# A change to a kernel

A Trainium2 kernel in raw Bass. Each change is traced through the code before it is run; then its result is given, and at the end why.

## The inputs

From the reference program:

~~~python
kernel_name = 'mk_conv_attn_hybrid_d2_conv_nchw128_r2_6cfd5d'
~~~

The reference program's inputs, by name, type and shape:

~~~text
x: float32 [2, 64, 32, 32]
L0_conv_Wq: float32 [64, 64]
L0_conv_bq: float32 [64]
L0_conv_Wk: float32 [64, 64]
L0_conv_bk: float32 [64]
L0_conv_Wv: float32 [64, 64]
L0_conv_bv: float32 [64]
L0_conv_Wo: float32 [64, 64]
L0_conv_bo: float32 [64]
L0_conv_gn_w: float32 [64]
L0_conv_gn_b: float32 [64]
L1_attn_v_matrix: float32 [4, 8, 1, 64, 64]
L1_attn_q_matrix: float32 [4, 8, 1, 64, 64]
L1_ffn_router_w: float32 [64, 8]
L1_ffn_router_b: float32 [8]
L1_ffn_expert_w: float32 [8, 64, 64]
L1_ffn_expert_b: float32 [8, 64]
~~~

## The kernel

This version passes the check below. Parts that the changes do not touch are left out, as marked.

~~~python
from contextlib import ExitStack
import concourse.bass as bass
from concourse import mybir
ALU = mybir.AluOpType
ACT = mybir.ActivationFunctionType
AX_X = mybir.AxisListType.X
F32 = mybir.dt.float32
BF16 = mybir.dt.bfloat16
U32 = mybir.dt.uint32
P = 128
B = 2
C = 64
N = 1024
H = 8
DH = C // H
HG = 4
NG = H // HG
NH = 512
HALVES = N // NH
TT = N // P
QB = 256
QT = QB // P
BLOCKS = [(b, g, qb) for b in range(B) for g in range(NG) for qb in range(N // QB)]
UNITS = TT * len(BLOCKS)
PAIRS = HG // 2
VW = 32
LAYERS = 4
NHEAD = 8
E = 8
SCALE = float(DH) ** -0.5
EPS = 1e-5
# ... lines 32 to 35 left out
MAX_ROW = 96
SCORE_ROWS = MAX_ROW + 3
LEAD = 15
PV_LAG = 3
# ... lines 40 to 52 stand in the diff
        def sem(name):
            return ctx.enter_context(nc.semaphore(name))
        parts_dram = nc.dram_tensor("parts_scratch", (B, STORED, P, N), BF16, kind="Internal").ap()
        max_dram = nc.dram_tensor("max_scratch", (len(BLOCKS), 3 * HG * QT, P), BF16, kind="Internal").ap()
        psum = ctx.enter_context(nc.psum_tensor("psum", [P, 8, 512], F32))
        cen2 = psum[:, 2:6, :].rearrange("p a (h n) -> p (a h) n", h=2)
        x_sb = sb("x_sb", [P, N])
        wqk_sb = sb("wqk_sb", [P, B, P])
        wv_sb = sb("wv_sb", [P, P])
# ... lines 62 to 74 stand in the diff
        ident_bf = cbf_sb[:, 0, :]
        select = cbf_sb[:, 1:, :]
        part = [sb(f"part{i}", [P, B, N], BF16) for i in range(3)]
        rest = sb("rest", [P, B, N])
        warm = sb("warm", [P, 2])
# ... lines 80 to 86 left out
        probs = sb("probs", [P, P_RING, HG, QB])
        o_sb = sb("o_sb", [P, 2, QB])
        rden = sb("rden", [P, 2, QT, HG])
        attn = sb("attn", [P, TT, B, C])
# ... lines 91 to 111 stand in the diff
        tt_f = sb("tt_f", [P, P])
        cen_rw = sb("cen_rw", [P, P + B * E])
        lg = sb("lg", [P, TT * B, E])
        lg2 = sb("lg2", [P, TT * B, E])
# ... lines 116 to 119 left out
        hot1 = sb("hot1", [P, TT * B, E])
        hot2 = sb("hot2", [P, TT * B, E])
        dlt = sb("dlt", [P, TT * B])
        ed = sb("ed", [P, TT * B])
        gate1 = sb("gate1", [P, TT * B])
        gate2 = sb("gate2", [P, TT * B])
        gates = sb("gates", [P, TT * B, E])
        gate_rest = sb("gate_rest", [P, TT * B, E])
        gate_part = sb("gate_part", [P, TT, P], BF16)
        gate_t = sb("gate_t", [P, N], BF16)
        expb_part = sb("expb_part", [P, 3, P], BF16)
        expb_rest = sb("expb_rest", [P, P])
# ... lines 132 to 148 stand in the diff
            if 0 <= v < UNITS:
                blk, k = divmod(v, TT)
                jobs.append(("max", blk, k // QT, k % QT))
            if v >= TT + 2 and (v - 2) % TT == 0 and (v - 2) // TT <= len(BLOCKS):
                jobs.append(("max_t", (v - 2) // TT - 1, 0, 0))
# ... lines 154 to 159 stand in the diff
            return max(r for r, job in enumerate(SLOT_JOBS) if job[:2] == (kind, blk)) + 1
        block = ctx.enter_context(nc.Block())
        @block.sync
        def _(sp):
            sp.dma_start(x_sb[:], x).then_inc(S["in_x"], 16)
            sp.dma_start(cols_sb[:], cols).then_inc(S["in_qk"], 16)
            sp.dma_start(wqk_sb[:], wqk).then_inc(S["in_qk"], 16)
            sp.dma_start(wv_sb[:], wv).then_inc(S["in_v"], 16)
            sp.dma_start(bv_sb[:], bv_row).then_inc(S["in_v"], 16)
            sp.dma_start(cbf_sb[:], cbf.rearrange("p (a n) -> p a n", n=P)).then_inc(S["in_c"], 16)
            sp.dma_start(kop[MAX_ROW:SCORE_ROWS, :, :, :], ones).then_inc(S["in_c"], 16)
            sp.wait_ge(S["zeroed_q"], 1)
            sp.wait_ge(S["zeroed_k"], 1)
# ... lines 173 to 201 left out
            sp.dma_start(consts_sb[:], consts[:, 0:6 * P].rearrange("p (a n) -> p a n", n=P)).then_inc(S["in_ident"], 16)
            store_parts(1)
            max_rows(2)
            operands(1, 0)
            max_rows(3)
            operands(1, 1)
# ... lines 208 to 218 stand in the diff
                sp.wait_ge(S["out_done"], c + 1)
                sp.dma_start(out[:, c * NH:(c + 1) * NH], res[:, c * NH:(c + 1) * NH]).then_inc(S["out_written"], 16)
            sp.wait_ge(S["out_written"], 32)
        @block.tensor
        def _(pe):
# ... lines 224 to 230 left out
            for t in range(TT):
                last = nc.tensor.matmul(psum[:, 2 + t // 4, (t % 4) * P:(t % 4 + 1) * P], x_sb[:, t * P:(t + 1) * P],
# ... lines 233 to 235 left out
            def fill_slot(job):
                kind, blk, j, t = job
                r = slot[0]
                slot[0] += 1
                if r >= 2:
                    pe.wait_ge(S["slot_free"], r - 1)
                b, g, qb = BLOCKS[blk]
                if kind == "max":
# ... lines 244 to 248 left out
                    for c in range(2):
                        last = nc.tensor.matmul(psum[:, 2 * (r % 2) + c, :], q,
                                                kop[0:MAX_ROW, b, g * HG + j, c * NH:(c + 1) * NH], start=True, stop=True)
                elif kind == "max_t":
                    pe.wait_ge(S["max_split"], blk + 1)
# ... lines 254 to 259 stand in the diff
                    for q in range(QT):
                        last = nc.tensor.transpose(psum[:, 2 * (r % 2), q * P:(q + 1) * P],
                                                   o_sb[:, blk % 2, q * P:(q + 1) * P], ident)
                last.then_inc(S["slot_full"], 1)
            def scores(u, pair):
                blk, mt = divmod(u, TT)
                b, g, qb = BLOCKS[blk]
                s = PAIRS * u + pair
                if mt == 0 and pair == 0:
                    pe.wait_ge(mrow_in[blk % 2], 16 * (blk // 2 + 1))
# ... lines 270 to 274 left out
                for i in range(2):
                    h = g * HG + 2 * pair + i
                    last = nc.tensor.matmul(psum[:, ST_BANKS[s % len(ST_BANKS)], i * QB:(i + 1) * QB],
# ... lines 278 to 280 left out
                last.then_inc(S["st_full"], 1)
            def values(u):
                blk, mt = divmod(u, TT)
                b, g, qb = BLOCKS[blk]
                pe.wait_ge(S["exp_done"], PAIRS * (u + 1))
                if mt == 0 and blk:
                    pe.wait_ge(S["o_copied"], blk)
                if u == 0:
                    pe.wait_ge(S["v_ready"], 1)
                for j in range(HG):
                    last = nc.tensor.matmul(psum[j * VW:(j + 1) * VW, PV_BANK, 0:QB], v_aug[:, mt, b, g * HG + j, :],
# ... lines 292 to 299 stand in the diff
                if jobs and not late:
                    fill_slot(jobs.pop(0))
                if 0 <= u < UNITS:
                    scores(u, 1)
                if jobs and not late:
                    fill_slot(jobs.pop(0))
                if 0 <= u - PV_LAG < UNITS:
# ... lines 307 to 331 stand in the diff
                pe.wait_ge(S["z_ready"], c + 1)
                for t in range(4 * c, 4 * c + 4):
                    last = nc.tensor.matmul(psum[:, 6, 0:P], z[:, t, :], z[:, t, :], start=t == 0, stop=t == TT - 1)
# ... lines 335 to 358 stand in the diff
                    nc.tensor.matmul(psum[:, 6, 0:P], gram[:], w_l[:], start=True, stop=True).then_inc(S["u_full"], 1)
                    nc.tensor.matmul(psum[:, 7, 0:P], w_l[:], tt_l[:] if l else ident,
                                     start=True, stop=True).then_inc(S["tt_full"], 1)
                    pe.wait_ge(S["u_ready"], l + 1)
                    nc.tensor.matmul(psum[:, 5, 0:P], w_l[:], u_l[:], start=True, stop=True).then_inc(S["gram_full"], 1)
                else:
                    nc.tensor.matmul(psum[:, 7, 0:P], tt_l[:], w_l[:], start=True, stop=True).then_inc(S["tt_full"], 1)
            pe.wait_ge(S["tt_ready"], LAYERS)
            pe.wait_ge(S["zt_ready"], 2)
# ... lines 368 to 371 left out
            for c in range(2):
                pe.wait_ge(S["t2_ready"], c + 1)
                for t in range(4 * c, 4 * c + 4):
                    last = nc.tensor.matmul(cen2[:, t, 0:P + B * E], t2[:, t * P:(t + 1) * P], cen_rw[:],
                                            start=True, stop=True, skip_group_check=True)
                last.then_inc(S["cen2_full"], 1)
            for c in range(2):
                pe.wait_ge(S["y_ready"], c + 1)
                for b in range(B):
                    for t in range(4 * c, 4 * c + 4):
                        last = nc.tensor.transpose(psum[:, YT_BANKS[2 * c + b], (t % 4) * P:(t % 4 + 1) * P],
                                                   y[:, t, b, :, :], ident)
# ... lines 384 to 412 stand in the diff
            def zero(op, b):
                return nc.gpsimd.memset(op[ZERO_FROM:MAX_ROW, b, :, :].bitcast(U32), 0)
            zero(kop, 0).then_inc(S["zeroed_k"], 1)
            pool.wait_ge(S["zeroed_k"], 1)
            nc.gpsimd.memset(v_aug[:], 0.0).then_inc(S["pool_chain"], 1)
            pool.wait_ge(S["pool_chain"], 1)
            nc.gpsimd.memset(v_aug[:, :, :, :, DH:DH + 1], 1.0).then_inc(S["zeroed_v"], 1)
            pool.wait_ge(S["zeroed_v"], 1)
            zero(kop, 1).then_inc(S["zeroed_k"], 1)
# ... lines 422 to 430 stand in the diff
                pool.wait_ge(S["pool_chain"], chain[0])
            split_done = {}
            def split(first, parts, rest_, last_inc):
                link(nc.gpsimd.tensor_copy(parts[0], first))
                link(nc.gpsimd.tensor_tensor(rest_, first, parts[0], ALU.subtract))
                link(nc.gpsimd.tensor_copy(parts[1], rest_))
                nc.gpsimd.tensor_tensor(parts[2], rest_, parts[1], ALU.subtract).then_inc(S[last_inc], 1)
                split_done[last_inc] = split_done.get(last_inc, 0) + 1
                pool.wait_ge(S[last_inc], split_done[last_inc])
            for blk in range(len(BLOCKS)):
                pool.wait_ge(S["slot_free"], jobs_until("max", blk))
                if blk >= 2:
                    pool.wait_ge(S["slot_free"], jobs_until("max_t", blk - 2))
                i = blk % 2
                split(negmax[:, i, :], [max_part[:, i, s, :] for s in range(3)], max_rest[:, i, :], "max_split")
                if blk == 0:
                    nc.gpsimd.memset(gate_part[:].bitcast(U32), 0).then_inc(S["gate_zeroed"], 1)
                    pool.wait_ge(S["gate_zeroed"], 1)
# ... lines 449 to 463 stand in the diff
            nc.scalar.activation(warm[:, 1:2], warm[:, 0:1], ACT.Exp).then_inc(S["warm"], 1)
            act.wait_ge(S["in_qk"], 32)
            for b in range(B):
                for hf in range(HALVES):
                    act.wait_ge(S["qk_full"], HALVES * b + hf + 1)
                    nc.scalar.activation(part[0][:, b, hf * NH:(hf + 1) * NH], psum[:, 4 + HALVES * b + hf, :],
                                         ACT.Identity, bias=cols_sb[:, 0:1]).then_inc(S["part_h"], 1)
                for hf in range(HALVES):
                    act.wait_ge(S["part_r"], HALVES * b + hf + 1)
                    nc.scalar.activation(part[1][:, b, hf * NH:(hf + 1) * NH], rest[:, b, hf * NH:(hf + 1) * NH],
                                         ACT.Copy).then_inc(S["part_m"], 1)
            for u in range(UNITS + PV_LAG + 1):
                if u < UNITS:
                    if u >= P_RING:
                        act.wait_ge(S["pv_done"], u - P_RING + 1)
                    for pair in range(PAIRS):
                        s = PAIRS * u + pair
                        act.wait_ge(S["st_full"], s + 1)
                        nc.scalar.activation(probs[:, u % P_RING, 2 * pair:2 * pair + 2, :],
                                             psum[:, ST_BANKS[s % len(ST_BANKS)], :].rearrange("p (i n) -> p i n", i=2),
                                             ACT.Exp, scale=SCALE).then_inc(S["exp_done"], 1)
                w = u - PV_LAG - (TT - 1)
                if w >= 0 and w % TT == 0:
                    blk = w // TT
                    act.wait_ge(S["pv_done"], TT * (blk + 1))
# ... lines 489 to 516 stand in the diff
                nc.scalar.activation(tt_l[:] if l < LAYERS - 1 else tt_f[:], psum[:, 7, 0:P],
                                     ACT.Copy).then_inc(S["tt_ready"], 1)
            for c in range(2):
# ... lines 520 to 535 stand in the diff
            chain = [0]
            def link(ins):
                chain[0] += 1
                ins.then_inc(S["dve_chain"], 1)
                dve.wait_ge(S["dve_chain"], chain[0])
            V.memset(warm[:], 0.0).then_inc(S["warm"], 1)
# ... lines 542 to 557 left out
            for t in range(TT):
                last = V.tensor_tensor(v_aug[:, t, :, :, 0:DH].rearrange("p b h d -> p (b h) d"),
# ... lines 560 to 562 left out
            for r, (kind, blk, j, t) in enumerate(SLOT_JOBS):
                bank = 2 * (r % 2)
# ... lines 565 to 567 left out
                if kind == "max":
                    if j == 0 and t == 0 and blk >= 2:
                        dve.wait_ge(S["max_split"], blk - 1)
                    V.tensor_reduce(negmax[:, i, j * QT + t:j * QT + t + 1],
                                    psum[:, bank:bank + 2, :].rearrange("p a n -> p (a n)"), AX_X, ALU.max,
                                    negate=True).then_inc(S["slot_free"], 1)
                elif kind == "max_t":
                    if blk >= 2:
# ... lines 576 to 581 stand in the diff
                    dst = attn[:, qb * QT:(qb + 1) * QT, b, g * HG * DH:(g + 1) * HG * DH]
# ... lines 583 to 604 stand in the diff
            for c in range(2):
# ... lines 606 to 632 stand in the diff
                    V.tensor_copy(u_l[:], psum[:, 6, 0:P]).then_inc(S["u_ready"], 1)
                    dve.wait_ge(S["gram_full"], l + 1)
                    V.tensor_copy(gram[:], psum[:, 5, 0:P]).then_inc(S["gram_ready"], 1)
            for c in range(2):
# ... lines 637 to 650 stand in the diff
            def over_tokens(v):
                return v[:].rearrange("p (o e) -> p o e", o=1).broadcast_to([P, G16, E])
            dve.wait_ge(S["in_rest"], 16 * IN_REST)
            V.tensor_tensor(lg[:].rearrange("p (t b) e -> p t b e", b=B),
                            cen2[:, :, P:P + B * E].rearrange("p t (b e) -> p t b e", b=B),
                            rstd[:].rearrange("p (t b o) -> p t b o", b=B, o=1).broadcast_to([P, TT, B, E]),
                            ALU.mult).then_inc(S["logits_read"], 1)
            dve.wait_ge(S["logits_read"], 1)
            link(V.tensor_tensor(lg[:], lg[:], over_tokens(rb_sb), ALU.add))
            def one_hot_of_largest(logits, largest, hot):
# ... lines 661 to 664 left out
                link(V.tensor_tensor(hot[:], over_tokens(weight_sb), over_e(pick), ALU.is_equal))
            one_hot_of_largest(lg, m1, hot1)
            link(V.scalar_tensor_tensor(out=lg2[:], in0=hot1[:], scalar=-3e38, in1=lg[:], op0=ALU.mult, op1=ALU.add))
# ... lines 668 to 679 stand in the diff
            gr = gate_rest[:].rearrange("p (t b) e -> p t (b e)", b=B)
            link(V.tensor_copy(gp[0], gf))
# ... lines 682 to 694 stand in the diff
            V.tensor_tensor(res[:, NH:], psum[:, MOE_BANKS[1], :], t2[:, NH:], ALU.add).then_inc(S["out_done"], 1)
def kernel(**inputs):
    import numpy as np
# ... lines 698 to 710 left out
    wqk = np.zeros((P, B, P), f32)
    for b in range(B):
        wqk[b * C:(b + 1) * C, b] = qk
# ... lines 714 to 723 stand in the diff
    expb[:3 * B * E] = np.tile(diag(get["ffn_expert_b"]), (3, 1))
    rb_row = np.broadcast_to(get["ffn_router_b"], (P, E))
    eye = np.eye(P, dtype=f32)
    group = C // 8
# ... lines 728 to 741 stand in the diff
    ones = np.ones((3, B, H, N), bf)
# ... lines 743 to 749 stand in the diff
        args.append(nc.dram_tensor(f"in_{name}", a.shape, mybir.dt.from_np(a.dtype), kind="ExternalInput").ap())
    args.append(nc.dram_tensor("out", (P, N), F32, kind="ExternalOutput").ap())
    conv_attn_hybrid_kernel(nc, *args)
    r = run_bass_kernel_spmd(nc, [arrays], core_ids=[0])
    return r.results[0]["out"].reshape(B, C, 32, 32)
~~~

## The check

Each version is built for the chip and then run in the instruction-level simulator with its race detector on. The run must end, and the outputs must be finite and agree with the reference within bounds. A version can fail by a data race, a semaphore race, a deadlock, NaN or inf, wrong values, a read of memory that it has not written, or a refusal by the build. The simulator fills memory that was never written with NaN and refuses most reads of bytes that still belong to an earlier tile.

## Change 1, to the kernel above

~~~diff
--- before.py
+++ after.py
@@ -40,13 +40,19 @@
 ST_BANKS = (4, 5, 6)
 PV_BANK = 7
 P_RING = 8
-IN_REST = 9
+IN_REST = 10
+PROJ_BANKS = (1, 3)
+CEN_BANKS = (0, 2)
 YT_BANKS = (6, 7, 0, 1)
-GB_BANKS = (3, 4, 5, 0)
+GT_BANKS = (2, 5)
+GB_BANKS = (3, 4, 5, 0, 1)
 MOE_BANKS = (6, 7)
-GB_LAG = 3
-MOE = [(c, b, k) for c in range(2) for b in range(B) for k in range(E // 2)]
-def conv_attn_hybrid_kernel(nc, x, wqk, wv, wo, cols, bv_row, vt, qt, router, expw, expb, rb_row, consts, cbf, ones, out):
+GB_LAG = 4
+MOE = [(c, b, k) for c in range(2) for k in range(E // 2) for b in range(B)]
+BY_POOL = [i for i in range(len(MOE)) if i % 3 == 1]
+BY_DVE = [i for i in range(len(MOE)) if i not in BY_POOL]
+SCALED = 6
+def conv_attn_hybrid_kernel(nc, x, wqk, wv, wo, cols, bv_row, vt, q_pairs, router, expw, expb, rb_row, consts, cbf, ones, out):
     with ExitStack() as ctx:
         def sb(name, shape, dt=F32):
             return ctx.enter_context(nc.sbuf_tensor(name, shape, dt))
@@ -62,13 +68,14 @@
         wo_sb = sb("wo_sb", [P, P])
         cols_sb = sb("cols_sb", [P, 4])
         bv_sb = sb("bv_sb", [P, P])
-        vt_sb = sb("vt_sb", [P, LAYERS, NHEAD * C])
-        qt_sb = sb("qt_sb", [P, LAYERS * NHEAD, P])
+        vt_sb = sb("vt_sb", [P, LAYERS, 2, NHEAD // 2 * C])
+        q_pair = sb("q_pair", [P, LAYERS, NHEAD // 2, C])
         rw_sb = sb("rw_sb", [P, B * E])
         expw_sb = sb("expw_sb", [P, E // 2, C])
         expb_sb = sb("expb_sb", [P, P])
         rb_sb = sb("rb_sb", [P, E])
         consts_sb = sb("consts_sb", [P, 6, P])
+        eye2_sb = sb("eye2_sb", [P, C])
         ident, centre, neg_avg, avg, diag_mask, ident_n = (consts_sb[:, i, :] for i in range(6))
         weight_sb = sb("weight_sb", [P, E])
         cbf_sb = sb("cbf_sb", [P, 1 + B * E // 2, P], BF16)
@@ -91,21 +98,23 @@
         spare_q = qop[:].rearrange("p b h n -> p (b h n)").bitcast(F32)
         y = spare_q[:, 0:2 * N].rearrange("p (t b u c) -> p t b u c", t=TT, b=B, u=2)
         yt2 = spare_q[:, 2 * N:4 * N].rearrange("p (b n) -> p b n", b=B)
-        scaled = spare_q[:, 4 * N:6 * N].rearrange("p (i n) -> p i n", n=NH)
-        res = spare_q[:, 6 * N:7 * N]
+        res = spare_q[:, 4 * N:5 * N]
+        scaled = spare_q[:, 5 * N:5 * N + SCALED * NH].rearrange("p (i n) -> p i n", n=NH)
         spare = probs[:].rearrange("p u j n -> p (u j n)").rearrange("p (a n) -> p a n", n=N)
-        attn_t, proj, aff, t1, z_t, t2 = (spare[:, i, :] for i in range(6))
+        aff, t1, z_t, t2 = (spare[:, i, :] for i in range(4))
+        gate_copy = spare[:, 4, :].rearrange("p (i n) -> p i n", n=NH)
         z, sq = (spare[:, i, :].rearrange("p (t c) -> p t c", c=P) for i in (6, 7))
+        attn_t = sb("attn_t", [P, N])
         bn = sb("bn", [P, 2, 6])
         mv = sb("mv", [P, 2])
-        neg_mean, diff, dev, grstd, gain, shift = (sb(n, [P, 1]) for n in ("neg_mean", "diff", "dev", "grstd", "gain", "shift"))
+        neg_mean, mean_b, diff, dev, grstd, gain, shift = (sb(n, [P, 1]) for n in ("neg_mean", "mean_b", "diff", "dev", "grstd", "gain", "shift"))
         ssq = sb("ssq", [P, TT * B])
         rstd = sb("rstd", [P, TT * B])
         var_eps = sb("var_eps", [P, TT * B])
-        gvar_eps = sb("gvar_eps", [P, 1])
-        minus_half = sb("minus_half", [P, TT * B])
+        root = sb("root", [P, TT * B])
+        newton = sb("newton", [P, TT * B])
         gram = sb("gram", [P, P])
-        gv = sb("gv", [P, NHEAD, C])
+        gv = sb("gv", [P, B, NHEAD // 2, C])
         w_l = sb("w_l", [P, P])
         u_l = sb("u_l", [P, P])
         tt_l = sb("tt_l", [P, P])
@@ -132,17 +141,18 @@
         names = (
             "warm in_x in_qk in_c in_v in_ident in_rest zeroed_q zeroed_q1 zeroed_k zeroed_v v_ready qk_full part_h part_r part_m part_l v_full "
             "slot_full slot_free st_full exp_done pv_done o_copied out_written pool_chain max_split max_out "
-            "dve_chain at_full at_sb0 at_sb1 wo_full proj_ready crw_full crw_ready mean_ready mean_full dev_ready var_full "
+            "dve_chain proj_full crw_full crw_ready mean_ready mean_full dev_ready var_full "
             "aff_ready affine_done t1_ready cen1_full sq1_ready z_ready gram0_full zt_full zt_ready gv_full gv_act gv_dve "
             "m_full w_ready u_full u_ready tt_full tt_ready gram_full gram_ready attn2_full t2_ready cen2_full sq2_ready "
             "y_ready yt_full yt_ready logits_read delta_ready exp2_ready gates_ready gate_zeroed gate_split gt_full "
-            "gt_ready vareps_ready rstd_ready gb_full scaled_ready moe_done out_done expb_split").split()
+            "gt_ready var_ready root_ready rstd_ready gt_ready2 gb_full gb_copied scaled_dve scaled_pool moe_done out_done expb_split").split()
         S = {n: sem(n) for n in names}
         ops_ready = [[sem(f"ops_ready{b}{g}") for g in range(NG)] for b in range(B)]
         mrow_in = [sem(f"mrow_in{i}") for i in range(2)]
         N_OPS = 2 * PARTS
         parts_out = [sem(f"parts_out{b}") for b in range(B)]
         jobs_at = {}
+        EARLY = TT * (len(BLOCKS) - 2) + PV_LAG + 3
         for u in range(-LEAD, UNITS + 8):
             v = u + LEAD
             jobs = []
@@ -154,6 +164,10 @@
             w = u - PV_LAG - 1
             if w >= TT and w % TT == 0 and w // TT <= len(BLOCKS):
                 jobs.append(("out_t", w // TT - 1, 0, 0))
+            if u == EARLY:
+                jobs.append(("attn_t", 0, 0, 0))
+            if u == UNITS + PV_LAG + 2:
+                jobs.append(("attn_t", 1, 0, 0))
             jobs_at[u] = jobs
         SLOT_JOBS = [j for u in range(-LEAD, UNITS + 8) for j in jobs_at[u]]
         def jobs_until(kind, blk):
@@ -208,11 +222,12 @@
             max_rows(4)
             for at, source in ((weight_sb[:], consts[:, 6 * P:6 * P + E]), (cen_rw[:, 0:P], consts[:, P:2 * P]),
                                (rw_sb[:], router), (wo_sb[:], wo), (expw_sb[:], expw), (expb_sb[:], expb),
-                               (rb_sb[:], rb_row)):
+                               (rb_sb[:], rb_row),
+                               (eye2_sb[:], consts[:, 6 * P + E:])):
                 sp.dma_start(at, source).then_inc(S["in_rest"], 16)
             max_rows(5)
             sp.dma_start(vt_sb[:], vt).then_inc(S["in_rest"], 16)
-            sp.dma_start(qt_sb[:], qt).then_inc(S["in_rest"], 16)
+            sp.dma_start(q_pair[:], q_pairs).then_inc(S["in_rest"], 16)
             for i in range(6, len(BLOCKS)):
                 max_rows(i)
             for c in range(2):
@@ -254,6 +269,11 @@
                     pe.wait_ge(S["in_c"], 32)
                     dst = psum[0:3 * HG * QT, 2 * (r % 2), 0:P // 2].bitcast(BF16)
                     last = nc.tensor.transpose(dst, max_part[:, blk % 2, :, :], ident_bf)
+                elif kind == "attn_t":
+                    pe.wait_ge(S["slot_free"], r)
+                    for q in range(TT // 2):
+                        last = nc.tensor.transpose(psum[:, 2 * (r % 2), q * P:(q + 1) * P],
+                                                   attn[:, blk * TT // 2 + q, :, :], ident)
                 else:
                     pe.wait_ge(S["o_copied"], blk + 1)
                     pe.wait_ge(S["in_ident"], 16)
@@ -292,8 +312,16 @@
                                             probs[:, u % P_RING, j, :], start=mt == 0, stop=mt == TT - 1,
                                             skip_group_check=True)
                 last.then_inc(S["pv_done"], 1)
+            def project(c):
+                pe.wait_ge(S["slot_free"], jobs_until("attn_t", c))
+                if c == 0:
+                    pe.wait_ge(S["in_rest"], 16 * IN_REST)
+                nc.tensor.matmul(psum[:, PROJ_BANKS[c], :], wo_sb[:], attn_t[:, c * NH:(c + 1) * NH],
+                                 start=True, stop=True).then_inc(S["proj_full"], 1)
             for u in range(-LEAD, UNITS + 8):
                 jobs = list(jobs_at[u])
+                if u == EARLY + 2:
+                    project(0)
                 late = len(jobs_at.get(u - 1, ())) > 1
                 if 0 <= u < UNITS:
                     scores(u, 0)
@@ -307,25 +335,16 @@
                     values(u - PV_LAG)
                 while jobs:
                     fill_slot(jobs.pop(0))
-            pe.wait_ge(S["in_rest"], 16 * IN_REST)
-            pe.wait_ge(S["slot_free"], len(SLOT_JOBS))
-            for t in range(TT):
-                last = nc.tensor.transpose(psum[:, t // 4, (t % 4) * P:(t % 4 + 1) * P], attn[:, t, :, :], ident)
-                if t % 4 == 3:
-                    last.then_inc(S["at_full"], 1)
+            project(1)
             nc.tensor.matmul(psum[:, 6, 0:B * E], centre, rw_sb[:], start=True, stop=True).then_inc(S["crw_full"], 1)
-            for c in range(2):
-                pe.wait_ge(S[f"at_sb{c}"], 1)
-                nc.tensor.matmul(psum[:, 2 + c, :], wo_sb[:], attn_t[:, c * NH:(c + 1) * NH],
-                                 start=True, stop=True).then_inc(S["wo_full"], 1)
             pe.wait_ge(S["mean_ready"], 1)
-            nc.tensor.matmul(psum[:, 4, 0:1], neg_avg, mv[:, 0:1], start=True, stop=True).then_inc(S["mean_full"], 1)
+            nc.tensor.matmul(psum[:, 4, 0:1], neg_avg, mean_b[:], start=True, stop=True).then_inc(S["mean_full"], 1)
             pe.wait_ge(S["dev_ready"], 1)
             nc.tensor.matmul(psum[:, 5, 0:1], avg, dev[:], start=True, stop=True).then_inc(S["var_full"], 1)
             for c in range(2):
                 pe.wait_ge(S["t1_ready"], c + 1)
                 for t in range(4 * c, 4 * c + 4):
-                    last = nc.tensor.matmul(psum[:, c, (t % 4) * P:(t % 4 + 1) * P], t1[:, t * P:(t + 1) * P], centre,
+                    last = nc.tensor.matmul(psum[:, CEN_BANKS[c], (t % 4) * P:(t % 4 + 1) * P], t1[:, t * P:(t + 1) * P], centre,
                                             start=True, stop=True, skip_group_check=True)
                 last.then_inc(S["cen1_full"], 1)
             for c in range(2):
@@ -335,24 +354,24 @@
             last.then_inc(S["gram0_full"], 1)
             for c in range(2):
                 for t in range(4 * c, 4 * c + 4):
-                    last = nc.tensor.transpose(psum[:, 2 + c, (t % 4) * P:(t % 4 + 1) * P], z[:, t, :], ident)
+                    last = nc.tensor.transpose(psum[:, PROJ_BANKS[c], (t % 4) * P:(t % 4 + 1) * P], z[:, t, :], ident)
                 last.then_inc(S["zt_full"], 1)
             for l in range(LAYERS):
                 pe.wait_ge(S["gram_ready"], l + 1)
                 if l:
                     pe.wait_ge(S["tt_ready"], l)
-                for c in range(2):
-                    nc.tensor.matmul(psum[:, (7, 5)[c], 0:NHEAD * C // 2], gram[:],
-                                     vt_sb[:, l, c * NHEAD * C // 2:(c + 1) * NHEAD * C // 2],
-                                     start=True, stop=True).then_inc(S["gv_full"], 1)
-                nc.tensor.matmul(psum[:, 4, 0:P], ident_n, ident, start=True, stop=False)
-                for j in range(NHEAD):
-                    if j == 0:
-                        pe.wait_ge(S["gv_act"], l + 1)
-                    if j == NHEAD // 2:
-                        pe.wait_ge(S["gv_dve"], l + 1)
-                    last = nc.tensor.matmul(psum[:, 4, 0:P], qt_sb[:, l * NHEAD + j, :],
-                                            gv[:, j:j + 1, :].broadcast_to([P, B, C]), start=False, stop=j == NHEAD - 1)
+                for b in range(B):
+                    for odd in range(2):
+                        last = nc.tensor.matmul(psum[odd * C:(odd + 1) * C, (7, 5)[b], 0:NHEAD // 2 * C],
+                                                gram[:, b * C:(b + 1) * C], vt_sb[:, l, odd, :],
+                                                start=True, stop=True, skip_group_check=True)
+                    last.then_inc(S["gv_full"], 1)
+                nc.tensor.matmul(psum[:, 4, 0:C], ident_n, eye2_sb[:], start=True, stop=False, skip_group_check=True)
+                for b in range(B):
+                    pe.wait_ge(S[("gv_act", "gv_dve")[b]], l + 1)
+                    for k in range(NHEAD // 2):
+                        last = nc.tensor.matmul(psum[b * C:(b + 1) * C, 4, 0:C], q_pair[:, l, k, :], gv[:, b, k, :],
+                                                start=False, stop=k == NHEAD // 2 - 1, skip_group_check=True)
                 last.then_inc(S["m_full"], 1)
                 pe.wait_ge(S["w_ready"], l + 1)
                 if l < LAYERS - 1:
@@ -384,29 +403,39 @@
                     last.then_inc(S["yt_full"], 1)
             pe.wait_ge(S["gate_split"], 1)
             pe.wait_ge(S["logits_read"], 1)
-            for t in range(TT):
-                last = nc.tensor.transpose(psum[:, 2, t * P // 2:(t + 1) * P // 2].bitcast(BF16), gate_part[:, t, :],
-                                           ident_bf)
-            last.then_inc(S["gt_full"], 1)
+            for c in range(2):
+                for t in range(TT // 2):
+                    last = nc.tensor.transpose(psum[:, GT_BANKS[c], t * P // 2:(t + 1) * P // 2].bitcast(BF16),
+                                               gate_part[:, c * TT // 2 + t, :], ident_bf)
+                last.then_inc(S["gt_full"], 1)
             pe.wait_ge(S["gt_ready"], 1)
+            pe.wait_ge(S["gt_ready2"], 1)
             pe.wait_ge(S["expb_split"], 1)
             pe.wait_ge(S["yt_ready"], 4)
-            for c in range(2):
-                for s in range(3):
-                    nc.tensor.matmul(psum[:, MOE_BANKS[c], :], expb_part[:, s, :], gate_t[:, c * NH:(c + 1) * NH],
-                                     start=s == 0, stop=False, skip_group_check=True)
             for i in range(len(MOE) + GB_LAG):
                 if i < len(MOE):
                     c, b, k = MOE[i]
-                    if i >= len(GB_BANKS):
-                        pe.wait_ge(S["scaled_ready"], i - len(GB_BANKS) + 1)
+                    r = i - len(GB_BANKS)
+                    if r in BY_DVE:
+                        pe.wait_ge(S["scaled_dve"], BY_DVE.index(r) + 1)
+                    elif r >= 0:
+                        pe.wait_ge(S["gb_copied"], BY_POOL.index(r) + 1)
                     nc.tensor.matmul(psum[:, GB_BANKS[i % len(GB_BANKS)], :], select[:, b * (E // 2) + k, :],
                                      gate_t[:, c * NH:(c + 1) * NH], start=True, stop=True).then_inc(S["gb_full"], 1)
-                if i >= GB_LAG:
-                    c, b, k = MOE[i - GB_LAG]
-                    pe.wait_ge(S["scaled_ready"], i - GB_LAG + 1)
+                r = i - GB_LAG
+                if r >= 0:
+                    c, b, k = MOE[r]
+                    if b == 0 and k == 0:
+                        for s in range(3):
+                            nc.tensor.matmul(psum[:, MOE_BANKS[c], :], expb_part[:, s, :],
+                                             gate_t[:, c * NH:(c + 1) * NH], start=s == 0, stop=False,
+                                             skip_group_check=True)
+                    if r in BY_DVE:
+                        pe.wait_ge(S["scaled_dve"], BY_DVE.index(r) + 1)
+                    else:
+                        pe.wait_ge(S["scaled_pool"], BY_POOL.index(r) + 1)
                     nc.tensor.matmul(psum[b * C:(b + 1) * C, MOE_BANKS[c], :], expw_sb[:, k, :],
-                                     scaled[:, (i - GB_LAG) % 4, :], start=False, stop=k == E // 2 - 1,
+                                     scaled[:, r % SCALED, :], start=False, stop=k == E // 2 - 1,
                                      skip_group_check=True).then_inc(S["moe_done"], 1)
         @block.gpsimd
         def _(pool):
@@ -422,9 +451,7 @@
             pool.wait_ge(S["zeroed_k"], 2)
             zero(qop, 1).then_inc(S["zeroed_q1"], 1)
             pool.wait_ge(S["zeroed_q1"], 1)
-            nc.gpsimd.memset(minus_half[:], -0.5).then_inc(S["pool_chain"], 1)
-            pool.wait_ge(S["pool_chain"], 2)
-            chain = [2]
+            chain = [1]
             def link(ins):
                 chain[0] += 1
                 ins.then_inc(S["pool_chain"], 1)
@@ -449,15 +476,16 @@
                 if blk == 10:
                     pool.wait_ge(S["in_rest"], 16 * IN_REST)
                     split(expb_sb[:], [expb_part[:, s, :] for s in range(3)], expb_rest[:], "expb_split")
-            for i in range(5):
-                pool.wait_ge(S["vareps_ready"], i + 1)
-                r = slice(8 * ((i - 1) % 2), 8 * ((i - 1) % 2) + 8)
-                if i == 0:
-                    ins = nc.gpsimd.tensor_tensor(grstd[:], gvar_eps[:], minus_half[:, 0:1], ALU.pow)
-                else:
-                    ins = nc.gpsimd.tensor_tensor(rstd[:, r], var_eps[:, r], minus_half[:, r], ALU.pow)
-                ins.then_inc(S["rstd_ready"], 1)
-                pool.wait_ge(S["rstd_ready"], i + 1)
+            for n, i in enumerate(BY_POOL):
+                c, b, k = MOE[i]
+                pool.wait_ge(S["gb_copied"], n + 1)
+                if i >= SCALED:
+                    pool.wait_ge(S["moe_done"], i - SCALED + 1)
+                if n == 0:
+                    pool.wait_ge(S["yt_ready"], 4)
+                nc.gpsimd.tensor_tensor(scaled[:, i % SCALED, :], gate_copy[:, n % 2, :],
+                                        yt2[:, b, c * NH:(c + 1) * NH], ALU.mult).then_inc(S["scaled_pool"], 1)
+                pool.wait_ge(S["scaled_pool"], n + 1)
         @block.scalar
         def _(act):
             act.wait_ge(S["warm"], 1)
@@ -489,28 +517,28 @@
                     if blk >= 2:
                         act.wait_ge(S["slot_free"], jobs_until("out_t", blk - 2))
                     nc.scalar.activation(o_sb[:, blk % 2, :], psum[:, PV_BANK, 0:QB], ACT.Copy).then_inc(S["o_copied"], 1)
-            act.wait_ge(S["at_full"], 1)
-            nc.scalar.activation(attn_t[:, 0:NH], psum[:, 0, :], ACT.Copy).then_inc(S["at_sb0"], 1)
+            nc.scalar.activation(warm[:, 1:2], warm[:, 0:1], ACT.Sqrt).then_inc(S["warm"], 1)
             act.wait_ge(S["crw_full"], 1)
             nc.scalar.activation(cen_rw[:, P:], psum[:, 6, 0:B * E], ACT.Copy).then_inc(S["crw_ready"], 1)
-            for c in range(2):
-                act.wait_ge(S["wo_full"], c + 1)
-                nc.scalar.activation(proj[:, c * NH:(c + 1) * NH], psum[:, 2 + c, :], ACT.Identity,
-                                     bias=cols_sb[:, 1:2]).then_inc(S["proj_ready"], 1)
+            def roots(i, n):
+                act.wait_ge(S["var_ready"], i + 1)
+                nc.scalar.activation(root[:, 0:n], var_eps[:, 0:n], ACT.Sqrt).then_inc(S["root_ready"], 1)
+            roots(0, 1)
             act.wait_ge(S["aff_ready"], 1)
             for c in range(2):
-                nc.scalar.activation(aff[:, c * NH:(c + 1) * NH], proj[:, c * NH:(c + 1) * NH], ACT.Identity,
+                nc.scalar.activation(aff[:, c * NH:(c + 1) * NH], psum[:, PROJ_BANKS[c], :], ACT.Identity,
                                      bias=shift[:], scale=gain[:]).then_inc(S["affine_done"], 1)
             for c in range(2):
                 act.wait_ge(S["cen1_full"], c + 1)
-                nc.scalar.activation(sq[:, 4 * c:4 * c + 4, :], psum[:, c, :].rearrange("p (t c) -> p t c", t=4),
+                nc.scalar.activation(sq[:, 4 * c:4 * c + 4, :], psum[:, CEN_BANKS[c], :].rearrange("p (t c) -> p t c", t=4),
                                      ACT.Square).then_inc(S["sq1_ready"], 1)
+            roots(1, TT * B)
             for c in range(2):
                 act.wait_ge(S["zt_full"], c + 1)
-                nc.scalar.activation(z_t[:, c * NH:(c + 1) * NH], psum[:, 2 + c, :], ACT.Copy).then_inc(S["zt_ready"], 1)
+                nc.scalar.activation(z_t[:, c * NH:(c + 1) * NH], psum[:, PROJ_BANKS[c], :], ACT.Copy).then_inc(S["zt_ready"], 1)
             for l in range(LAYERS):
                 act.wait_ge(S["gv_full"], 2 * l + 1)
-                nc.scalar.activation(gv[:, 0:NHEAD // 2, :],
+                nc.scalar.activation(gv[:, 0, :, :],
                                      psum[:, 7, 0:NHEAD * C // 2].rearrange("p (j c) -> p j c", c=C),
                                      ACT.Copy).then_inc(S["gv_act"], 1)
                 act.wait_ge(S["tt_full"], l + 1)
@@ -520,16 +548,33 @@
                 act.wait_ge(S["cen2_full"], c + 1)
                 nc.scalar.activation(sq[:, 4 * c:4 * c + 4, :], cen2[:, 4 * c:4 * c + 4, 0:P],
                                      ACT.Square).then_inc(S["sq2_ready"], 1)
+            roots(2, TT * B)
+            def normalise(c):
+                act.wait_ge(S["rstd_ready"], 1)
+                for t in range(4 * c, 4 * c + 4):
+                    for b in range(B):
+                        last = nc.scalar.activation(y[:, t, b, :, :],
+                                                    cen2[:, t:t + 1, b * C:(b + 1) * C].broadcast_to([P, 2, C]), ACT.Copy,
+                                                    scale=rstd[:, t * B + b:t * B + b + 1])
+                last.then_inc(S["y_ready"], 1)
+            normalise(0)
+            act.wait_ge(S["delta_ready"], 1)
+            nc.scalar.activation(ed[:], dlt[:], ACT.Exp).then_inc(S["exp2_ready"], 1)
+            normalise(1)
             for i in range(4):
                 c, b = divmod(i, 2)
                 act.wait_ge(S["yt_full"], i + 1)
                 nc.scalar.activation(yt2[:, b, c * NH:(c + 1) * NH], psum[:, YT_BANKS[i], :],
                                      ACT.Copy).then_inc(S["yt_ready"], 1)
-                if i == 1:
-                    act.wait_ge(S["delta_ready"], 1)
-                    nc.scalar.activation(ed[:], dlt[:], ACT.Exp).then_inc(S["exp2_ready"], 1)
             act.wait_ge(S["gt_full"], 1)
-            nc.scalar.activation(gate_t[:], psum[:, 2, :].bitcast(BF16), ACT.Copy).then_inc(S["gt_ready"], 1)
+            nc.scalar.activation(gate_t[:, 0:NH], psum[:, GT_BANKS[0], 0:NH // 2].bitcast(BF16),
+                                 ACT.Copy).then_inc(S["gt_ready"], 1)
+            for n, i in enumerate(BY_POOL):
+                act.wait_ge(S["gb_full"], i + 1)
+                if n >= 2:
+                    act.wait_ge(S["scaled_pool"], n - 1)
+                nc.scalar.activation(gate_copy[:, n % 2, :], psum[:, GB_BANKS[i % len(GB_BANKS)], :],
+                                     ACT.Copy).then_inc(S["gb_copied"], 1)
         @block.vector
         def _(dve):
             V = nc.vector
@@ -576,6 +621,10 @@
                         dve.wait_ge(mrow_in[i], 16 * (blk // 2))
                     V.tensor_copy(max_row[:, i, :], psum[0:3 * HG * QT, bank, 0:P // 2].bitcast(BF16)
                                   ).then_inc(S["slot_free"], 1)
+                elif kind == "attn_t":
+                    V.tensor_copy(attn_t[:, blk * NH:(blk + 1) * NH], psum[:, bank, :]).then_inc(S["slot_free"], 1)
+                    dve.wait_ge(S["proj_full"], blk + 1)
+                    link(V.bn_stats(bn[:, blk, :], psum[:, PROJ_BANKS[blk], :]))
                 else:
                     o = psum[:, bank, 0:QT * P].rearrange("p (t j v) -> p t j v", t=QT, j=HG)
                     link(V.reciprocal(rden[:, i, :, :], o[:, :, :, DH]))
@@ -583,22 +632,25 @@
                     V.tensor_tensor(dst.rearrange("p t (j d) -> p t j d", j=HG), o[:, :, :, 0:DH],
                                     rden[:, i, :, :].rearrange("p t (j o) -> p t j o", o=1).broadcast_to([P, QT, HG, DH]),
                                     ALU.mult).then_inc(S["slot_free"], 1)
-            dve.wait_ge(S["at_full"], 2)
-            V.tensor_copy(attn_t[:, NH:], psum[:, 1, :]).then_inc(S["at_sb1"], 1)
-            for c in range(2):
-                dve.wait_ge(S["proj_ready"], c + 1)
-                last = V.bn_stats(bn[:, c, :], proj[:, c * NH:(c + 1) * NH])
-            link(last)
-            V.bn_aggr(mv[:], bn[:].rearrange("p a b -> p (a b)")).then_inc(S["mean_ready"], 1)
+            link(V.bn_aggr(mv[:], bn[:].rearrange("p a b -> p (a b)")))
+            V.tensor_tensor(mean_b[:], mv[:, 0:1], cols_sb[:, 1:2], ALU.add).then_inc(S["mean_ready"], 1)
             dve.wait_ge(S["mean_full"], 1)
             dve.wait_ge(S["mean_ready"], 1)
-            link(V.tensor_copy(neg_mean[:], psum[:, 4, 0:1]))
-            link(V.tensor_tensor(diff[:], mv[:, 0:1], neg_mean[:], ALU.add))
+            link(V.tensor_tensor(diff[:], psum[:, 4, 0:1], mean_b[:], ALU.add))
             V.scalar_tensor_tensor(out=dev[:], in0=diff[:], scalar=diff[:], in1=mv[:, 1:2], op0=ALU.mult,
                                    op1=ALU.add).then_inc(S["dev_ready"], 1)
+            link(V.tensor_tensor(neg_mean[:], psum[:, 4, 0:1], cols_sb[:, 1:2], ALU.add))
+            def reciprocal_root(i, variance, scale, out, n):
+                v, y0, w = var_eps[:, 0:n], root[:, 0:n], newton[:, 0:n]
+                V.tensor_scalar(v, variance, scale, EPS, ALU.mult, ALU.add).then_inc(S["var_ready"], 1)
+                dve.wait_ge(S["var_ready"], i + 1)
+                dve.wait_ge(S["root_ready"], i + 1)
+                link(V.reciprocal(y0, y0))
+                link(V.tensor_tensor(w, y0, y0, ALU.mult))
+                link(V.scalar_tensor_tensor(out=w, in0=w, scalar=-0.5, in1=v, op0=ALU.mult, op1=ALU.mult))
+                return V.scalar_tensor_tensor(out=out, in0=w, scalar=1.5, in1=y0, op0=ALU.add, op1=ALU.mult)
             dve.wait_ge(S["var_full"], 1)
-            V.tensor_scalar(gvar_eps[:], psum[:, 5, 0:1], EPS, None, ALU.add).then_inc(S["vareps_ready"], 1)
-            dve.wait_ge(S["rstd_ready"], 1)
+            link(reciprocal_root(0, psum[:, 5, 0:1], 1.0, grstd[:], 1))
             link(V.tensor_tensor(gain[:], grstd[:], cols_sb[:, 2:3], ALU.mult))
             V.scalar_tensor_tensor(out=shift[:], in0=neg_mean[:], scalar=gain[:], in1=cols_sb[:, 3:4], op0=ALU.mult,
                                    op1=ALU.add).then_inc(S["aff_ready"], 1)
@@ -606,27 +658,30 @@
                 dve.wait_ge(S["affine_done"], c + 1)
                 V.tensor_tensor(t1[:, c * NH:(c + 1) * NH], aff[:, c * NH:(c + 1) * NH], x_sb[:, c * NH:(c + 1) * NH],
                                 ALU.add).then_inc(S["t1_ready"], 1)
-            def rstd_of(c, norm):
-                r = slice(8 * c, 8 * c + 8)
-                link(V.tensor_reduce(ssq[:, r], sq[:, 4 * c:4 * c + 4, :].rearrange("p t (b c) -> p (t b) c", b=B), AX_X,
-                                     ALU.add))
-                V.tensor_scalar(var_eps[:, r], ssq[:, r], 1.0 / C, EPS, ALU.mult, ALU.add).then_inc(S["vareps_ready"], 1)
-                dve.wait_ge(S["rstd_ready"], 2 + 2 * norm + c)
-                return rstd[:, r].rearrange("p (t b o) -> p t b o", b=B, o=1)
-            for c in range(2):
-                dve.wait_ge(S["sq1_ready"], c + 1)
-                r = rstd_of(c, 0)
+            def token_rstd(norm):
+                for c in range(2):
+                    dve.wait_ge(S[f"sq{norm}_ready"], c + 1)
+                    last = V.tensor_reduce(ssq[:, 8 * c:8 * c + 8],
+                                           sq[:, 4 * c:4 * c + 4, :].rearrange("p t (b c) -> p (t b) c", b=B), AX_X,
+                                           ALU.add)
+                link(last)
+                return reciprocal_root(norm, ssq[:], 1.0 / C, rstd[:], TT * B)
+            link(token_rstd(1))
+            for c in range(2):
                 V.tensor_tensor(z[:, 4 * c:4 * c + 4, :].rearrange("p t (b c) -> p t b c", b=B),
-                                psum[:, c, :].rearrange("p (t b c) -> p t b c", b=B, c=C),
-                                r.broadcast_to([P, 4, B, C]), ALU.mult).then_inc(S["z_ready"], 1)
+                                psum[:, CEN_BANKS[c], :].rearrange("p (t b c) -> p t b c", b=B, c=C),
+                                rstd[:, 8 * c:8 * c + 8].rearrange("p (t b o) -> p t b o", b=B, o=1)
+                                .broadcast_to([P, 4, B, C]), ALU.mult).then_inc(S["z_ready"], 1)
             dve.wait_ge(S["gram0_full"], 1)
             V.tensor_tensor(gram[:], psum[:, 6, 0:P], diag_mask, ALU.mult).then_inc(S["gram_ready"], 1)
             for l in range(LAYERS):
                 dve.wait_ge(S["gv_full"], 2 * l + 2)
-                V.tensor_copy(gv[:, NHEAD // 2:, :],
+                V.tensor_copy(gv[:, 1, :, :],
                               psum[:, 5, 0:NHEAD * C // 2].rearrange("p (j c) -> p j c", c=C)).then_inc(S["gv_dve"], 1)
                 dve.wait_ge(S["m_full"], l + 1)
-                V.scalar_tensor_tensor(out=w_l[:], in0=psum[:, 4, 0:P], scalar=1.0 / (N * NHEAD), in1=diag_mask,
+                V.scalar_tensor_tensor(out=w_l[:].rearrange("p (b c) -> p b c", b=B),
+                                       in0=psum[:, 4:5, 0:C].broadcast_to([P, B, C]), scalar=1.0 / (N * NHEAD),
+                                       in1=diag_mask.rearrange("p (b c) -> p b c", b=B),
                                        op0=ALU.mult, op1=ALU.mult).then_inc(S["w_ready"], 1)
                 if l < LAYERS - 1:
                     dve.wait_ge(S["u_full"], l + 1)
@@ -637,14 +692,8 @@
                 dve.wait_ge(S["attn2_full"], c + 1)
                 V.tensor_tensor(t2[:, c * NH:(c + 1) * NH], psum[:, c, :], t1[:, c * NH:(c + 1) * NH],
                                 ALU.add).then_inc(S["t2_ready"], 1)
-            for c in range(2):
-                dve.wait_ge(S["sq2_ready"], c + 1)
-                r = rstd_of(c, 1)
-                for dup in range(2):
-                    last = V.tensor_tensor(y[:, 4 * c:4 * c + 4, :, dup, :],
-                                           cen2[:, 4 * c:4 * c + 4, 0:P].rearrange("p t (b c) -> p t b c", b=B),
-                                           r.broadcast_to([P, 4, B, C]), ALU.mult)
-                last.then_inc(S["y_ready"], 1)
+            token_rstd(2).then_inc(S["rstd_ready"], 1)
+            dve.wait_ge(S["rstd_ready"], 1)
             G16 = TT * B
             def over_e(v):
                 return v[:].rearrange("p (a o) -> p a o", o=1).broadcast_to([P, G16, E])
@@ -668,12 +717,11 @@
             one_hot_of_largest(lg2, m2, hot2)
             V.tensor_tensor(dlt[:], m2[:], m1[:], ALU.subtract).then_inc(S["delta_ready"], 1)
             dve.wait_ge(S["exp2_ready"], 1)
+            V.tensor_tensor(hot2[:], hot2[:], over_e(ed), ALU.mult)
             link(V.tensor_scalar(gate1[:], ed[:], 1.0, None, ALU.add))
+            V.tensor_tensor(gates[:], hot1[:], hot2[:], ALU.add)
             link(V.reciprocal(gate1[:], gate1[:]))
-            link(V.tensor_tensor(gate2[:], ed[:], gate1[:], ALU.mult))
-            link(V.tensor_tensor(hot1[:], hot1[:], over_e(gate1), ALU.mult))
-            link(V.tensor_tensor(hot2[:], hot2[:], over_e(gate2), ALU.mult))
-            link(V.tensor_tensor(gates[:], hot1[:], hot2[:], ALU.add))
+            link(V.tensor_tensor(gates[:], gates[:], over_e(gate1), ALU.mult))
             dve.wait_ge(S["gate_zeroed"], 1)
             gp = [gate_part[:, :, s * B * E:(s + 1) * B * E] for s in range(3)]
             gf = gates[:].rearrange("p (t b) e -> p t (b e)", b=B)
@@ -682,13 +730,16 @@
             link(V.tensor_tensor(gr, gf, gp[0], ALU.subtract))
             link(V.tensor_copy(gp[1], gr))
             V.tensor_tensor(gp[2], gr, gp[1], ALU.subtract).then_inc(S["gate_split"], 1)
-            for i, (c, b, k) in enumerate(MOE):
+            dve.wait_ge(S["gt_full"], 2)
+            V.tensor_copy(gate_t[:, NH:], psum[:, GT_BANKS[1], 0:NH // 2].bitcast(BF16)).then_inc(S["gt_ready2"], 1)
+            for n, i in enumerate(BY_DVE):
+                c, b, k = MOE[i]
                 dve.wait_ge(S["gb_full"], i + 1)
-                if i >= 4:
-                    dve.wait_ge(S["moe_done"], i - 3)
-                V.tensor_tensor(scaled[:, i % 4, :], psum[:, GB_BANKS[i % len(GB_BANKS)], :],
-                                yt2[:, b, c * NH:(c + 1) * NH], ALU.mult).then_inc(S["scaled_ready"], 1)
-                if i == len(MOE) // 2 + GB_LAG:
+                if i >= SCALED:
+                    dve.wait_ge(S["moe_done"], i - SCALED + 1)
+                V.tensor_tensor(scaled[:, i % SCALED, :], psum[:, GB_BANKS[i % len(GB_BANKS)], :],
+                                yt2[:, b, c * NH:(c + 1) * NH], ALU.mult).then_inc(S["scaled_dve"], 1)
+                if i == len(MOE) - 3:
                     dve.wait_ge(S["moe_done"], len(MOE) // 2)
                     V.tensor_tensor(res[:, 0:NH], psum[:, MOE_BANKS[0], :], t2[:, 0:NH], ALU.add).then_inc(S["out_done"], 1)
             dve.wait_ge(S["moe_done"], len(MOE))
@@ -714,10 +765,9 @@
     cols = np.stack([by_channel(get["bq"], get["bk"])[:, 0]] + [np.tile(get[n], B) for n in ("bo", "gn_w", "gn_b")], 1)
     bv_row = np.broadcast_to(np.tile(get["bv"], B), (P, P))
     v, q = get["attn_v_matrix"][:, :, 0], get["attn_q_matrix"][:, :, 0]
-    vt = np.tile(v.transpose(3, 0, 1, 2).reshape(C, LAYERS, NHEAD * C), (B, 1, 1))
-    qt = np.zeros((P, LAYERS * NHEAD, P), f32)
-    for b in range(B):
-        qt[b * C:(b + 1) * C, :, b * C:(b + 1) * C] = q.transpose(3, 0, 1, 2).reshape(C, LAYERS * NHEAD, C)
+    by_parity = v.reshape(LAYERS, NHEAD // 2, 2, C, C)
+    vt = np.tile(by_parity.transpose(4, 0, 2, 1, 3).reshape(C, LAYERS, 2, NHEAD // 2 * C), (B, 1, 1, 1))
+    q_pairs = q.reshape(LAYERS, NHEAD // 2, 2, C, C).transpose(2, 4, 0, 1, 3).reshape(P, LAYERS, NHEAD // 2, C)
     cen_r = diag(get["ffn_router_w"])
     expw = get["ffn_expert_w"].reshape(E // 2, 2 * C, C).transpose(1, 0, 2)
     expb = np.zeros((P, P), f32)
@@ -728,14 +778,12 @@
     avg = np.kron(np.eye(P // group), np.full((group, group), 1.0 / group)).astype(f32)
     centre = eye - diag(np.full((C, C), 1.0 / C, f32))
     consts = np.concatenate([eye, centre, -avg, avg, diag(np.ones((C, C), f32)), eye * (N * NHEAD),
-                             np.broadcast_to(np.arange(E, 0, -1, dtype=f32), (P, E))], 1)
+                             np.broadcast_to(np.arange(E, 0, -1, dtype=f32), (P, E)), np.tile(np.eye(C, dtype=f32), (B, 1))], 1)
     select = np.zeros((P, B * E // 2, P), f32)
     for s in range(3):
         for b in range(B):
             for e in range(E):
                 select[(s * B + b) * E + e, b * (E // 2) + e // 2, (e % 2) * C:(e % 2 + 1) * C] = 1
-    from concourse import mybir as mb
-    bf = mb.dt.np(mb.dt.bfloat16) if hasattr(mb.dt, "np") else None
     import ml_dtypes
     bf = ml_dtypes.bfloat16
     cbf = np.concatenate([eye.astype(bf), select.reshape(P, -1).astype(bf)], 1)
@@ -743,7 +791,7 @@
     nc = bacc.Bacc("TRN2", target_bir_lowering=False, num_devices=1)
     arrays, args = {}, []
     for name, a in dict(x=x, wqk=wqk, wv=diag(get["Wv"].T.copy()), wo=diag(get["Wo"].T.copy()), cols=cols, bv_row=bv_row, vt=vt,
-                        qt=qt, router=cen_r, expw=expw, expb=expb, rb_row=rb_row, consts=consts, cbf=cbf,
+                        q_pairs=q_pairs, router=cen_r, expw=expw, expb=expb, rb_row=rb_row, consts=consts, cbf=cbf,
                         ones=ones).items():
         a = np.ascontiguousarray(a)
         arrays[f"in_{name}"] = a
~~~

### Trace

**Step 1. Hunks in order.**
- Constants: IN_REST 10; PROJ_BANKS, CEN_BANKS and GT_BANKS added; GB_BANKS now five; GB_LAG 4; MOE reordered to c, k, b; BY_POOL, BY_DVE and SCALED = 6 added.
- SBUF: `q_pair` replaces `qt_sb`; `eye2_sb`, `mean_b`, `root`, `newton` added; `attn_t` leaves `spare`; `res` and `scaled` move; `gate_copy` is new.
- Semaphores: `proj_full`, `var_ready`, `root_ready`, `gt_ready2`, `gb_copied`, `scaled_dve`, `scaled_pool` added.
- Slot jobs: "attn_t" at EARLY and at UNITS + PV_LAG + 2.
- SP: one more load; `q_pairs`.
- PE: slot transposes, `project`, gv/m by parity, split gate transposes, new MoE loop.
- Pool: pow loop gone, five `scaled` products added.
- ACT: Sqrt, affine from PSUM, y, half of gate_t, gate copies.
- DVE: bn_stats from PSUM, Newton root, w_l broadcast, gates, MoE over BY_DVE.
- Host: vt, q_pairs, consts.

**Step 2. Space and aliases.** `qt_sb` was 32·128·4 = 16 KiB per partition and `q_pair` is 4·4·64·4 = 4 KiB; `attn_t` adds 4 KiB, so SBUF shrinks. qop viewed as fp32 holds 8N: y 0–2N, yt2 2N–4N, res 4N–5N, scaled 5N + 6·512 = 8N. It fits. In `spare`, indices 0–4, 6 and 7 are distinct.

**Step 3. Do the attn_t jobs see finished tiles?** There are 16 blocks and UNITS = 128, so EARLY = 8·14 + 6 = 118. out_t of block 13 is at u = 116 (w = 112), and blocks 12 and 13 complete tiles 0–3. `pe.wait_ge(S["slot_free"], r)` makes every earlier slot finish. out_t of block 15 is at u = 132 and attn_t 1 at u = 133, inside the range that ends at 135. The data are ready.

**Step 4. Can DVE's wait on `proj_full` lock the loop?** DVE increments `slot_free` before it waits, and `project(0)` at u = 120 needs that count and in_rest 160. The loads are eight in the tuple plus vt and q_pairs, ten in all, 160. No slot job lies at u = 119, so PE reaches the matmul. Banks 1 and 3 are only used by max jobs, the last at u = 112. That closes it.

**Step 5. Group norm.** mean_b = mean + bo; bank 4 holds the negative group mean; diff adds the two; neg_mean = bank 4 + bo, which is what an affine over the unbiased projection needs. ACT reads banks 1 and 3 after `aff_ready`, and z's transposes overwrite them after `t1_ready`, which follows `affine_done`. The order holds.

**Step 6. Newton roots.** var_ready and root_ready run 1, 2, 3 in step on both engines. w = −0.5·v·y0², then (w + 1.5)·y0. Each dependent DVE instruction is behind a `link` or a semaphore. The values are right.

**Step 7. gv and m.** `by_parity.transpose(4, 0, 2, 1, 3)` puts (odd, k, o) in vt. The output rows odd·64 hold parity, and bank (7, 5)[b] holds the batch. q_pairs has rows (odd, i), matching gv's partitions. Output starts 0 and 64 are legal column tiles. The identity matmul opens bank 4 with start=True over all quadrants, and the halves add onto it. `w_ready` guards bank 4 for the next layer.

**Step 8. Do ACT and DVE meet on the cen2 banks?** After `rstd_ready` reaches 1, ACT runs `normalise(0)`, reading banks 2 and 3, while DVE's logits product reads `cen2[:, :, P:P + B * E]` over banks 2–5. Both wait on the same semaphore, and nothing orders one after the other. The Trainium skill's PSUM page says a ScalarE read with a VectorE read of one bank and quadrant collides on the chip. Both are reads, so whether the check reports it is not settled by the printed lines. The suspicion stays open as a possible B.

**Step 9. Gates.** hot2·ed and hot1 + hot2 carry no link of their own, but each is followed by a linked DVE instruction before its result is read. Gate transposes use bank 2 and bank 5, one reader each. `logits_read` and `y_ready` 2 protect both banks.

**Step 10. MoE counts on PE, Pool and ACT.** len(MOE) = 2·4·2 = 16. BY_POOL = 1, 4, 7, 10, 13; BY_DVE = 0, 2, 3, 5, 6, 8, 9, 11, 12, 14, 15. First trip: i = 0 fills bank 3. At i = 5, r = 0 needs scaled_dve 1. At i = 6, r = 1 needs gb_copied 1. Item 6 reuses scaled slot 0 after moe_done 1, which is item 0's matmul. The last PE trip, i = 19, consumes r = 15 after scaled_dve 11. gate_copy slot 0 at n = 2 waits for scaled_pool 1. These rings close, and GpSimd reads only SBUF.

**Step 11. Who writes the first half of `res`?** The line is `if i == len(MOE) - 3:`, inside `for n, i in enumerate(BY_DVE)`. len(MOE) − 3 = 13, and 13 % 3 = 1, so 13 is in BY_POOL. DVE's i takes 12, then 14, and never 13. The body, `V.tensor_tensor(res[:, 0:NH], ...).then_inc(S["out_done"], 1)`, is therefore never emitted. Before the change the loop covered every i, so its condition fired once.

**Step 12. What follows on SP.** The only increment of `out_done` left is that of the final `V.tensor_tensor(res[:, NH:], ...)`, so it stops at 1. SP's loop has `sp.wait_ge(S["out_done"], c + 1)`. For c = 0 the wait passes on the second half's increment, and SP sends `res[:, 0:NH]`, which holds old qop bytes, to the output. For c = 1 SP needs 2, which nobody supplies. `out_written` stops at 16, and the wait for 32 is never reached. SP stays blocked after every other engine has finished.

**Step 13. Could that stale DMA be named first?** res columns 0:512 alias qop of batch 1. The printed row bounds end at SCORE_ROWS = 99, so partitions from 99 up may never have been written. The qop loads are left out, so this is unproven. A copy of such bytes could be reported as G; if it is not, the run would hang right after.

**Step 14. Weighing.** The missing `out_done` increment is certain on every schedule: the run cannot end. The cen2 bank overlap of step 8 comes earlier, but it is a pair of reads and only possibly reported; the stale output read is also only possible. The forecast is that the run stops with SP waiting for `out_done` to reach 2.

Verdict before the run: it deadlocks (chance of passing: 2 in 100).

### Result

The version failed with a data race.

~~~text
PsumBankConflict: PSUM bank conflict (core 0): DVE READ(psum) and the earlier Activation READ(psum) both use PSUM bank 2, partitions 0-31, and nothing orders them: the earlier instruction is Activation instruction #306 and engine DVE is only synchronized with Activation instructions through #302.
Prior Instruction I-3381 : ACT Activation out=[dt.float32@qop_set+384:[[8192, 128], [1, 128]]] in=[dt.float32@psum_set+1344:[[4096, 128], [0, 2], [1, 64]], 0, dt.float32@rstd_set+3:[[16, 128], [1, 1]], 0] func=ActivationFunctionType.Copy 
Current Instruction I-3939 : DVE TensorTensor wait:S[in_rest]>=160 out=[dt.float32@lg_set:[[128, 128], [1, 128]]] in=[dt.float32@psum_set+1152:[[4096, 128], [256, 8], [1, 16]], dt.float32@rstd_set:[[16, 128], [1, 16], [0, 8]]] op=AluOpType.mult  update:S[logits_read]++1
~~~

## Trying a fix

Step 8 found the reported fault: ACT #306, an activation of `normalise(0)` scaled by `rstd_set+3`, and DVE's `lg` product both read bank 2 after `rstd_ready` 1, with DVE synchronized only through #302. Steps 11 and 12 found a hidden one: `len(MOE) - 3` is 13, absent from `BY_DVE`, so `out_done` stops at 1.

~~~diff
--- before.py
+++ after.py
@@ -551,5 +551,5 @@
             roots(2, TT * B)
             def normalise(c):
-                act.wait_ge(S["rstd_ready"], 1)
+                act.wait_ge(S["logits_read"], 1)
                 for t in range(4 * c, 4 * c + 4):
                     for b in range(B):
@@ -740,5 +740,5 @@
                 V.tensor_tensor(scaled[:, i % SCALED, :], psum[:, GB_BANKS[i % len(GB_BANKS)], :],
                                 yt2[:, b, c * NH:(c + 1) * NH], ALU.mult).then_inc(S["scaled_dve"], 1)
-                if i == len(MOE) - 3:
+                if i == len(MOE) - 4:
                     dve.wait_ge(S["moe_done"], len(MOE) // 2)
                     V.tensor_tensor(res[:, 0:NH], psum[:, MOE_BANKS[0], :], t2[:, 0:NH], ALU.add).then_inc(S["out_done"], 1)
~~~

`logits_read` follows DVE's wait on `rstd_ready`, so one wait gives ACT finished `rstd` values and keeps its reads of banks 2 to 5 behind DVE's. The logits product needs nothing from `normalise`, so no ring forms. DVE does visit 12; `moe_done` 8 there needs only products through item 7, and both `out_done` increments then exist. The remaining risk is another conflict in the large change that the first report hid. Chance of passing: 85 in 100.

The patched version passed the check.

The pass confirms that `logits_read` orders the reported pair, and that with the first half of `res` written the run ends. No run tested either hunk alone, the missing increment was never seen to hang, and the patched version was not run on a chip. The patch cures both faults. It gives up the overlap of `normalise(0)` with the logits product, which that conflict forbids on the banks they share, and undoes no other part of the change.

## Why change 1 failed

The deciding rule is on the Trainium skill's PSUM page: a ScalarE read and a VectorE read of one bank and quadrant at the same time collide, even at disjoint columns, raise an error and mostly return wrong data. A run on a chip is exposed to this whenever the reads overlap in time (not run). Before the change DVE wrote `y` itself, so one engine made both reads.

For the second fault, a wait needs as many increments as it counts, and an increment under a condition exists only if the loop visits that value. The old loop visited every item.

The trace in hindsight. Step 8 found the exact pair, then stopped at "Both are reads, so whether the check reports it is not settled by the printed lines." The PSUM page counts reads against reads, and the result reports the pair as a data race. The missing order was visible: DVE increments `logits_read` after its read, and `normalise` did not wait for it.

Step 14 then ranked the missing `out_done` first as the certain fault and called the overlap "only possibly reported". The missing order was just as certain, and it comes earlier in the program than SP's wait, as step 14 itself noted.

Steps 11 and 12 stand as a second fault by the code, though no run shows the hang.

Step 4's "Banks 1 and 3 are only used by max jobs" is too narrow: the matmuls into `psum[:, 2 + t // 4, ...]` before the loop also write bank 3. They come long before `project(0)`, so its conclusion stands.

To carry over. When a change moves a PSUM access to another engine, list the reads and writes of the same bank and quadrant that other engines make and find the waits that order each pair. Two engines released by one semaphore are not ordered by that alone, and two unordered reads of one bank and quadrant from different engines count as a conflict. When a loop is narrowed to a subset, check that each index tested inside it is still visited.
